# A change to a kernel

A Trainium2 kernel in raw Bass. Each change is traced through the code before it is run; then its result is given, and at the end why.

## The inputs

From the reference program:

~~~python
kernel_name = 'mk_prb_d1_jaxref_r2_836a6c'
~~~

The reference program's inputs, by name, type and shape:

~~~text
L0_attn_x: float32 [8, 1024, 512]
L0_attn_time_decay: float32 [16, 1]
L0_attn_time_first: float32 [16, 1]
L0_attn_time_mix: float32 [1, 1, 512]
L0_attn_Wk: float32 [512, 512]
L0_attn_Wv: float32 [512, 512]
L0_attn_Wr: float32 [512, 512]
L0_attn_Wo: float32 [512, 512]
L0_ffn_weight: float32 [512, 512]
L0_ffn_ln_gamma: float32 [512]
L0_ffn_ln_beta: float32 [512]
~~~

## The kernel

This version passes the check below. Parts that the changes do not touch are left out, as marked.

~~~python
from contextlib import ExitStack
import math
import concourse.bass as bass
from concourse import mybir
F32 = mybir.dt.float32
F32R = mybir.dt.float32r
ALU = mybir.AluOpType
ACT = mybir.ActivationFunctionType
AX = mybir.AxisListType
P = 128
TILE = 512
LN_EPS = 1e-5
FFN_LN_EPS = 1e-3
# ... lines 14 to 19 left out
SLOT_KINDS = ["ffn_own0", "ffn_other0", "mix_own1", "ffn_own1", "ffn_other1", "mix_next0"]
SLOTS = [(kind, ch) for kind in SLOT_KINDS for ch in range(4)]
SLOT_KINDS_B = ["ffn_other0", "ffn_own0", "mix_own1", "ffn_other1", "ffn_own1", "mix_next0"]
SLOTS_B = [(kind, ch) for kind in SLOT_KINDS_B for ch in range(4)]
STATS_ORDER = ["other0", "own1", "other1", "next0"]
FFN_AFTER = {4: "other0", 9: "own0", 16: "other1", 21: "own1"}
FFN_TILES = ["other0", "own0", "other1", "own1"]
RING = 4
FFN_ROOM = 176640
ROW_AFTER = {9: 1, 21: 0}
BANK_USES = {"A": ["attn0", "attn1"],
             "B": ["other0", "attn0", "other1", "attn1"]}
ATTN0_AFTER = 12
def mixed_decay_kernel(nc, x, constants, weights, Wf, out):
    B, T, C = x.shape
    CH = C // P
    Q = TILE // P
    HALF = B // 2
    assert (CH, Q, T // TILE, 2 * HALF) == (4, 4, 2, B)
# ... lines 39 to 42 left out
    scratch = nc.dram_tensor("attn_scratch", (HALF, T, C), F32, kind="Internal").ap()
    scratch_t = scratch.rearrange("b (t q p) c -> b t p q c", q=Q, p=P)
    ffn_in = nc.dram_tensor("ffn_input", (B, 2, CH, P, TILE), F32, kind="Internal").ap()
    inv_row = nc.dram_tensor("mix_over_ffn", (HALF, 2, TILE), F32, kind="Internal").ap()
    with ExitStack() as ctx:
        def sb(name, shape, dt=F32, align=32):
            return ctx.enter_context(nc.sbuf_tensor(name, shape, dt, align_bytes=align))
        def sem(name):
            return ctx.enter_context(nc.semaphore(name))
        bnst = sb("bn_stats", [P, Q, 6])
        mv = sb("mean_var", [P, 2, Q, 2])
        st = sb("stat_work", [P, 6, Q])
        own = sb("own_stats", [P, 2, 4, Q])
        names = ["k", "v", "r", "o"]
        WH = {n: sb(f"w{n}_hi", [P, CH, C], F32R) for n in names}
        WL = {n: sb(f"w{n}_lo", [P, CH, C], F32R) for n in names}
        WQ = sb("w_ternary", [P, CH, C], F32R)
        X = [sb(f"x{t}", [P, Q, C]) for t in range(2)]
        XN = sb("normed", [P, Q, C])
        ZA = sb("other", [P, Q, C])
        ZB = sb("parked", [P, Q, C])
        U = sb("evacuated", [P, RING, TILE])
        WS = sb("shifted_part", [P, 2, TILE])
        XH = [sb(f"xm_hi{t}", [P, CH, TILE], F32R) for t in range(2)]
        XL = [sb(f"xm_lo{t}", [P, CH, TILE], F32R) for t in range(2)]
# ... lines 68 to 73 stand in the diff
        RH = sb("rwkv_hi", [P, CH, TILE], F32R)
        RL = sb("rwkv_lo", [P, CH, TILE], F32R)
        BC = sb("mix_over_ffn_row", [P, TILE])
        S = sb("scans", [P, 2, TILE + 1])
# ... lines 78 to 80 left out
        tmx, gam, bet, decay, first = (cst[:, i * CH:(i + 1) * CH] for i in range(5))
        tmx1 = sb("one_minus_mix", [P, CH])
        state = sb("state", [P, CH, 2])
        last_x = sb("last_token", [P, CH])
# ... lines 85 to 90 stand in the diff
        oth = sb("other_stats", [P, 4, Q])
        am = sb("absmax", [P, 4 * CH])
        mx = sb("absmax_all", [P, 4 * CH])
        sc = sb("scalars", [P, 8])
# ... lines 95 to 97 left out
        KVR = ctx.enter_context(nc.psum_tensor("kvr", [P, 3, TILE], F32))
        OUT = ctx.enter_context(nc.psum_tensor("out_banks", [P, Q, C], F32))
        TB = ctx.enter_context(nc.psum_tensor("transposed", [P, TILE], F32))
# ... lines 101 to 103 left out
        s_oth = sem("other_loaded")
# ... lines 105 to 126 left out
        act_ls = sem("act_ln_sums")
        act_y = sem("act_quotient")
        act_rh = sem("act_rwkv_hi")
        act_u = sem("act_evacuated")
# ... lines 131 to 136 stand in the diff
        dve_w = sem("dve_w_lo")
        dve_q = sem("dve_quantise")
        dve_min = sem("dve_k_clamped")
        dve_kv = sem("dve_kv")
# ... lines 141 to 148 left out
        dve_bn = sem("dve_bn_stats")
        dve_mv = sem("dve_mean_var")
        dve_out = sem("dve_out_banks_added")
        dve_s = sem("dve_scalars")
        pool_id = sem("pool_ident")
        pool_step = sem("pool_steps")
# ... lines 155 to 168 stand in the diff
            return n if ph == "P" else CH + len(SLOTS) * b + n
        def is_virtual(n):
            return SLOTS[n][0].startswith("ffn_own")
        def pe_slots_before(b, ph, n):
            if ph == "P":
                return n
            per_batch = sum(not is_virtual(k) for k in range(len(SLOTS)))
            return CH + per_batch * b + sum(not is_virtual(k) for k in range(n))
        def virtual_before(b, n):
            return 2 * CH * b + sum(is_virtual(k) for k in range(n))
        def ffn_stores_before(b, n):
            return 2 * b + sum(kind.startswith("ffn_own") for kind, _ in SLOTS[n % RING:n:RING])
        def mixes_before(b, n):
            return 2 * CH * (b - HALF) + sum(kind.startswith("mix") for kind, _ in SLOTS_B[:n])
        def splits_before(b, ph, n):
            if ph == "P":
                return n
            if ph == "A":
                return CH + 2 * CH * b + sum(kind.startswith("mix") for kind, _ in SLOTS[:n])
            return CH + 2 * CH * HALF + len(SLOTS) * (b - HALF) + n
        def is_split(ph, n):
            return ph != "A" or SLOTS[n][0].startswith("mix")
        def slot_of(ph, n):
            return ("mix_next0", n) if ph == "P" else (SLOTS_B if ph == "B" else SLOTS)[n]
        def first_slot(kind, ph="A"):
            return (SLOTS_B if ph == "B" else SLOTS).index((kind, 0))
        def normed_count(b, ph, kind):
            if ph == "A":
                return 2 * b + ["mix_own1", "mix_next0"].index(kind) + 1
            return 2 * HALF
        def stats_number(b, ph, tile):
            if ph == "A":
# ... lines 201 to 207 stand in the diff
            before = Q * BANK_USES[ph].index(what)
            if ph == "A":
                return 2 * Q * b + before
            return 2 * Q * HALF + 4 * Q * (b - HALF) + before
        def slot_ahead(g, is_last):
            return None if is_last and SLOTS[g][0] == "mix_next0" else g
        def ahead_of_part2(n):
            return n is not None and (n + 1 == len(SLOTS) or "mix" in SLOTS[n][0] or "mix" in SLOTS[n + 1][0])
# ... lines 216 to 224 left out
        RAW = {"k": ZB[:, :, :], "v": X[1][:, :, :], "r": KV[:, :, :, :].rearrange("p a b n -> p (a b) n"),
# ... lines 226 to 228 left out
        def _(sp):
            def load_weight(n):
                i = names.index(n)
                sp.dma_start(RAW[n], weights[i].rearrange("(i p) c -> p i c", p=P)).then_inc(s_w[i], 16)
            sp.dma_start(cst[:, :], constants).then_inc(s_small, 16)
            for q in range(Q):
                sp.dma_start(X[0][:, q, :], x_t[0, 0][:, q, :]).then_inc(s_xq[q], 16)
            for n in "kvr":
                load_weight(n)
            sp.dma_start(ZA[:, :, :], x_t[HALF, 0]).then_inc(s_oth, 16)
# ... lines 239 to 241 left out
            sp.dma_start(X[1][:, :, :], x_t[0, 1]).then_inc(s_x[1], 16)
            def store_ffn_input(b, n):
                kind, ch = SLOTS[n]
                bb = b + HALF if "other" in kind else b
                sp.wait_ge(act_u, slots_before(b, "A", n) + 1)
                if "other" in kind:
# ... lines 248 to 254 left out
            def load_mix_input(b, t):
                sp.dma_start(XN[:, :, :], ffn_in[b, t].rearrange("c p n -> p c n")).then_inc(s_mix, 16)
                sp.dma_start(BC[:, :], inv_row[b - HALF, t].rearrange("(o n) -> o n", o=1)
                             .to_broadcast([P, TILE])).then_inc(s_bc, 16)
            def batch_a(b, is_last=False):
                for n in range(7):
                    store_ffn_input(b, n)
                sp.wait_ge(pe_t, pe_slots_before(b, "A", first_slot("ffn_other0") + CH))
                sp.dma_start(ZA[:, :, :], x_t[b + HALF, 1]).then_inc(s_oth, 16)
# ... lines 264 to 267 left out
                sp.dma_start(scratch_t[b, 0], X[0][:, :, :]).then_inc(s_xst[0], 16)
                store_ffn_input(b, 13)
                sp.wait_ge(s_xst[0], 16 * b + 16)
                sp.dma_start(X[0][:, :, :], x_t[b + 1, 0]).then_inc(s_x[0], 16)
                for n in range(14, 19):
                    store_ffn_input(b, n)
                if not is_last:
                    sp.wait_ge(pe_t, pe_slots_before(b, "A", first_slot("ffn_other1") + CH))
                    sp.dma_start(ZA[:, :, :], x_t[b + HALF + 1, 0]).then_inc(s_oth, 16)
                store_ffn_input(b, 19)
                store_row(b, 1)
                if is_last:
# ... lines 280 to 285 left out
                    sp.wait_ge(pe_t, pe_slots_before(b, "A", first_slot("ffn_other1") + CH))
                    for ch in range(CH):
                        sp.dma_start(ZA[:, ch, :], ffn_in[0, 0, ch]).then_inc(s_fld[ch], 16)
                    sp.wait_ge(pe_t, pe_slots_before(b, "A", len(SLOTS)))
                    sp.wait_ge(dve_x, splits_before(b, "A", len(SLOTS)) - 1)
                    load_mix_input(HALF, 1)
                sp.wait_ge(dve_out, BANKS + bank_use(b, "A", "attn1") + Q)
                sp.dma_start(scratch_t[b, 1], X[1][:, :, :]).then_inc(s_xst[1], 16)
# ... lines 294 to 299 left out
                sp.dma_start(X[1][:, :, :], x_t[b + 1, 1]).then_inc(s_x[1], 16)
# ... lines 301 to 303 left out
            def load_ffn_input(b, what, ch):
# ... lines 305 to 307 left out
                sp.wait_ge(act_u, slots_before(before, "B", first_slot(f"ffn_{last}", "B") + ch) + 1)
                sp.dma_start(ZA[:, ch, :], ffn_in[bb, int(what[-1]), ch]).then_inc(s_fld[ch], 16)
            def batch_b(b, is_last=False):
# ... lines 311 to 313 left out
                sp.wait_ge(dve_out, BANKS + bank_use(b, "B", "other0") + Q)
# ... lines 315 to 319 left out
                if not is_last:
                    sp.wait_ge(pool_v, mixes_before(b, first_slot("mix_own1") + CH))
                    load_mix_input(b + 1, 0)
                sp.wait_ge(dve_out, BANKS + bank_use(b, "B", "attn0") + Q)
                sp.dma_start(out_t[b, 0], X[0][:, :, :]).then_inc(s_xst[0], 16)
                load_ffn_input(b, "own1", 0)
                sp.wait_ge(s_xst[0], 16 * b + 16)
                if not is_last:
                    sp.dma_start(X[0][:, :, :], x_t[b + 1, 0]).then_inc(s_x[0], 16)
                for ch in range(1, CH):
                    load_ffn_input(b, "own1", ch)
                sp.wait_ge(dve_out, BANKS + bank_use(b, "B", "other1") + Q)
# ... lines 332 to 335 left out
                if not is_last:
                    sp.wait_ge(pool_v, mixes_before(b, len(SLOTS)))
                    load_mix_input(b + 1, 1)
                if is_last:
                    for q in range(Q):
                        sp.wait_ge(dve_out, BANKS + bank_use(b, "B", "attn1") + q + 1)
                        sp.dma_start(out_t[b, 1][:, q, :], X[1][:, q, :]).then_inc(s_xst[1], 16)
                else:
                    sp.wait_ge(dve_out, BANKS + bank_use(b, "B", "attn1") + Q)
                    sp.dma_start(out_t[b, 1], X[1][:, :, :]).then_inc(s_xst[1], 16)
# ... lines 346 to 348 left out
                sp.wait_ge(s_xst[1], 16 * b + (16 * Q if is_last else 16))
                if not is_last:
                    sp.dma_start(X[1][:, :, :], x_t[b + 1, 1]).then_inc(s_x[1], 16)
# ... lines 352 to 358 left out
        def _(pe):
            pe.sem_inc(pe_g, CREDIT)
            pe.sem_inc(pe_row, 2)
            pe.sem_inc(pe_rw, BANKS - 1)
            pe.sem_inc(pe_ah, CH)
# ... lines 364 to 371 left out
            for normed in (pool_xn, act_xn):
                pe.wait_ge(normed, CREDIT)
# ... lines 374 to 383 left out
            def slot(b, ph, n):
                kind, ch = slot_of(ph, n)
                pe.wait_ge(act_u, slots_before(b, ph, {4: 0, 5: 0, 16: 12, 17: 12}.get(n, n - 1)))
# ... lines 387 to 390 left out
                if n % CH == 0:
# ... lines 392 to 394 left out
                    else:
                        for normed in (pool_xn, act_xn):
                            pe.wait_ge(normed, CREDIT + normed_count(b, ph, kind))
                transpose_slot(b, ph, n, ZA if "other" in kind else XN)
            def project(b, ph, g):
# ... lines 400 to 404 left out
                pe.wait_ge((act_k, dve_kv, act_r)[m], CREDIT + CHUNKS * b + c)
                for ch in range(CH):
                    if j == 0 and m == 0:
                        slot0 = first_slot("mix_own1") if t == 1 else -CH
                        pe.wait_ge(dve_lo, RING + slots_before(b, ph, slot0 + ch) + 1)
# ... lines 410 to 415 left out
            def attn_out(b, ph, t):
                first_bank = bank_use(b, ph, f"attn{t}")
                pe.wait_ge(dve_w, 4 * CH)
                for j in range(CH):
                    pe.wait_ge(dve_rl, RING + CHUNKS * b + 4 * t + j + 1)
                    for q in range(Q):
                        if j == 0 and ph == "A":
                            pe.wait_ge(dve_out, first_bank + q + 1)
                            if q == 0:
                                pe.wait_ge(act_row, 2 * b + 2 + t)
                            if q == Q - 1:
                                pe.wait_ge(act_u, slots_before(b, ph, len(SLOTS) - 1 if t else ATTN0_AFTER))
# ... lines 428 to 437 left out
            def ffn_out(b, what):
                own_tile = what.startswith("own")
                first_bank = bank_use(b, "B", f"attn{what[-1]}" if own_tile else what)
                start_slot = first_slot(f"ffn_{what}", "B")
                pe.wait_ge(act_q, CH)
                for ch in range(CH):
                    pe.wait_ge(dve_lo, RING + slots_before(b, "any", start_slot + ch) + 1)
# ... lines 445 to 455 left out
            def batch(b, ph, is_last=False, is_first=False):
                for g in range(GROUPS):
                    n = slot_ahead(g, is_last)
# ... lines 459 to 482 left out
            batch(B - 1, "B", is_last=True)
        @block.scalar
        def _(act):
# ... lines 486 to 491 stand in the diff
            def evacuate(b, ph, n):
                kind, ch = slot_of(ph, n)
                bank = slot_bank(ph, n)
                m = slots_before(b, ph, n)
# ... lines 496 to 502 stand in the diff
                if mix and ph != "P":
                    act.wait_ge(dve_x, splits_before(b, ph, n) - (1 if ph == "B" else 2 if n % CH else 0))
                r = n % RING
                if ph == "A":
                    act.wait_ge(s_fst[r], 16 * ffn_stores_before(b, n))
                if mix and ph == "B":
                    act.wait_ge(pool_v, mixes_before(b, n) + 1)
                    nc.scalar.activation(WS[:, n % 2, :], U[:, r, :], ACT.Copy,
                                         scale=tmx1[:, ch:ch + 1]).then_inc(act_u, 1)
                elif mix:
                    if ph != "P":
                        nc.scalar.activation(Y[:, ch, :], bank, ACT.Copy)
                        nc.scalar.activation(U[:, r, :], bank, ACT.Copy, scale=tmx[:, ch:ch + 1])
                    nc.scalar.activation(shifted(ph, n), bank, ACT.Copy,
                                         scale=tmx1[:, ch:ch + 1]).then_inc(act_u, 1)
                elif ph == "A":
                    if "other" in kind:
# ... lines 520 to 522 left out
                    nc.scalar.activation(U[:, r, :], Y[:, ch, :] if virtual else bank, ACT.Identity,
                                         bias=bet[:, ch:ch + 1],
                                         scale=gam[:, ch:ch + 1]).then_inc(act_u, 1)
                else:
                    act.wait_ge(s_fld[ch], 16 * (CH * (b - HALF) + FFN_TILES.index(kind[4:]) + 1))
                    if "other" in kind:
                        nc.scalar.activation(U[:, r, :], ZA[:, ch, :], ACT.Copy,
                                             scale=sc[:, 2:3]).then_inc(act_u, 1)
                    else:
                        nc.scalar.activation(U[:, r, :], ZA[:, ch, :], ACT.Identity, bias=betb[:, ch:ch + 1],
                                             scale=gamb[:, ch:ch + 1]).then_inc(act_u, 1)
            def high_part(b, ph, n):
# ... lines 535 to 538 left out
                if kind.startswith("mix"):
                    t = int(kind[-1])
                    if kind == "mix_own1":
                        act.wait_ge(pe_g, CREDIT + GROUPS * b)
                    elif ph != "P":
                        act.wait_ge(pe_g, CREDIT + GROUPS * b + GROUPS // 2)
                    dst = XH[t][:, ch, :]
                else:
                    t = kind[-1]
                    if kind.startswith("ffn_own") and ch == CH - 1:
                        act.wait_ge(pe_out, bank_use(b, ph, f"other{t}") + Q)
                    else:
                        before = {"ffn_other0": 0, "ffn_own0": CH, "ffn_other1": 2 * CH - 1,
                                  "ffn_own1": 3 * CH - 1}[kind]
# ... lines 553 to 558 stand in the diff
                    tile, dst, src, stats = f"other{t}", ZA, ZA, oth
                else:
                    tile, dst, src, stats = ("own1" if t else "next0"), XN, X[t], own[:, t]
                ffn = kind.startswith("ffn")
                i = stats_number(b, ph, tile)
                act.wait_ge(pool_step, STEPS + steps_before(i, ph) + (OTHER_STEPS if "other" in kind else MIX_STEPS))
                for q in ACT_CHUNKS:
                    last = nc.scalar.activation(dst[:, q, :], src[:, q, :], ACT.Identity,
                                                bias=stats[:, 2 * ffn + 1, q:q + 1],
                                                scale=stats[:, 2 * ffn, q:q + 1])
                last.then_inc(act_za if "other" in kind else act_xn, 1)
            NORMALISE_AT = {2: "ffn_other0", 6: "mix_own1", 14: "ffn_other1", 18: "mix_next0"}
            def weight_hi(n):
                act.wait_ge(s_w[names.index(n)], 16)
# ... lines 573 to 575 left out
            nc.scalar.activation(first[:, :], first[:, :], ACT.Exp)
            nc.scalar.activation(decay[:, :], decay[:, :], ACT.Exp).then_inc(act_c, 1)
            act.wait_ge(act_c, 1)
            nc.scalar.activation(decay[:, :], decay[:, :], ACT.Exp, scale=-1.0).then_inc(act_c, 1)
            act.wait_ge(pool_step, STEPS + MIX_STEPS)
            for q in ACT_CHUNKS:
                last = nc.scalar.activation(XN[:, q, :], X[0][:, q, :], ACT.Identity,
                                            bias=own[:, 0, 1, q:q + 1], scale=own[:, 0, 0, q:q + 1])
# ... lines 584 to 591 left out
            for ch in range(CH):
                last = nc.scalar.activation(Y[:, ch, :], first_banks[ch], ACT.Copy)
            last.then_inc(act_first, 1)
            copy_row(0, 0, TB[:, :])
            act.wait_ge(dve_w, 3 * CH)
            def exp_k(b, c):
                act.wait_ge(pe_g, CREDIT + GROUPS * b + 3 * c + 1)
                act.wait_ge(dve_rl, CHUNKS * b + c + 1)
                nc.scalar.activation(KV[:, c % 2, 0, :], KVR[:, 0, :], ACT.Exp).then_inc(act_k, 1)
            def exp_r(b, c):
                act.wait_ge(pe_g, CREDIT + GROUPS * b + 3 * c + 3)
                nc.scalar.activation(E[:, c % 2, :], KVR[:, 2, :], ACT.Exp, scale=-1.0).then_inc(act_r, 1)
                act.wait_ge(act_r, CREDIT + CHUNKS * b + c + 1)
                nc.scalar.activation(E[:, c % 2, :], E[:, c % 2, :], ACT.Ln, bias=one_c[:, :]).then_inc(act_le, 1)
            def ln_sums(b, c):
                act.wait_ge(dve_sum, CREDIT + CHUNKS * b + c + 1)
                nc.scalar.activation(KV[:, c % 2, 0, :], KV[:, c % 2, 0, :], ACT.Ln,
                                     bias=eps_k[:, :]).then_inc(act_ls, 1)
            def quotient(b, c):
                act.wait_ge(dve_l, CHUNKS * b + c + 1)
                nc.scalar.activation(E[:, c % 2, :], E[:, c % 2, :], ACT.Exp, scale=-1.0).then_inc(act_y, 1)
            def rwkv_hi(b, ph, c):
# ... lines 614 to 619 left out
                else:
                    act.wait_ge(pe_rw, 3 * (2 * b) + CH - 1)
                    if ph == "B":
                        act.wait_ge(pe_out, bank_use(b, ph, "other0"))
                nc.scalar.activation(RH[:, j, :], KV[:, c % 2, 1, :], ACT.Copy).then_inc(act_rh, 1)
            def batch(b, ph, is_last=False, last_a=False):
                last = None
                for g in range(GROUPS):
                    c, m = divmod(g, 3)
                    n = slot_ahead(g, is_last)
# ... lines 630 to 646 left out
                    if m == 0:
                        exp_k(b, c)
                        if c:
                            ln_sums(b, c - 1)
# ... lines 651 to 656 stand in the diff
                        if c and c != CH and not hurry:
                            rwkv_hi(b, ph, c - 1)
                        if g == ATTN0_AFTER - 1:
                            high_part(b, ph, last)
# ... lines 661 to 665 left out
                elif last is not None:
                    high_part(b, ph, last)
                quotient(b, CHUNKS - 1)
                rwkv_hi(b, ph, CHUNKS - 1)
# ... lines 670 to 675 stand in the diff
                        nc.scalar.activation(WQ[:, i, :], ZB[:, i, :], ACT.Sign,
                                             bias=round_c[:, :]).then_inc(act_q, 1)
            with act.Fori(0, HALF - 1) as b:
                batch(b, "A")
            batch(HALF - 1, "A", last_a=True)
# ... lines 681 to 683 left out
            batch(B - 1, "B", is_last=True)
        @block.vector
        def _(dve):
            V = nc.vector
            dve.sem_inc(dve_kv, CREDIT)
            dve.sem_inc(dve_sum, CREDIT)
            dve.sem_inc(dve_rl, RING)
            dve.sem_inc(dve_lo, RING)
            dve.sem_inc(dve_out, BANKS)
            V.memset(eps_k[:, :], K_EPS)
            V.memset(round_c[:, :], -ROUND)
            V.memset(one_c[:, :], 1.0)
# ... lines 696 to 718 stand in the diff
                        return
                    dve.wait_ge(s_x[0], 16 * b + 16)
                    src = X[0]
# ... lines 722 to 731 stand in the diff
                r = n % RING
                dve.wait_ge(act_u, m + 1)
                if ph == "P":
                    bank, scale = first_banks[n], tmx[:, ch:ch + 1]
                    V.tensor_copy(last_x[:, ch:ch + 1], shifted(ph, n)[:, TILE - 1:TILE])
                    V.tensor_scalar(U[:, r, 0:1], bank[:, 0:1], scale, None, ALU.mult)
                    V.scalar_tensor_tensor(U[:, r, 1:TILE], bank[:, 1:TILE], scale, shifted(ph, n)[:, 0:TILE - 1],
                                           ALU.mult, ALU.add).then_inc(dve_x, 1)
                elif kind.startswith("mix") and ph == "B":
                    scale = tmx[:, ch:ch + 1]
                    if kind.endswith("0"):
                        V.tensor_copy(last_x[:, ch:ch + 1], WS[:, n % 2, TILE - 1:TILE])
                        V.tensor_scalar(U[:, r, 0:1], U[:, r, 0:1], scale, None, ALU.mult)
                    else:
                        V.scalar_tensor_tensor(U[:, r, 0:1], U[:, r, 0:1], scale, last_x[:, ch:ch + 1],
                                               ALU.mult, ALU.add)
                    V.scalar_tensor_tensor(U[:, r, 1:TILE], U[:, r, 1:TILE], scale, WS[:, n % 2, 0:TILE - 1],
                                           ALU.mult, ALU.add).then_inc(dve_x, 1)
                elif kind.startswith("mix"):
                    if kind.endswith("0"):
                        V.tensor_copy(last_x[:, ch:ch + 1], shifted(ph, n)[:, TILE - 1:TILE])
                    else:
                        V.tensor_tensor(U[:, r, 0:1], U[:, r, 0:1], last_x[:, ch:ch + 1], ALU.add)
                    V.tensor_tensor(U[:, r, 1:TILE], U[:, r, 1:TILE], shifted(ph, n)[:, 0:TILE - 1],
                                    ALU.add).then_inc(dve_x, 1)
                elif ph == "A":
                    if n == 0:
                        dve.wait_ge(dve_mx, b + 1)
                    col = n if n < first_slot("mix_own1") else n - CH
                    V.tensor_reduce(am[:, col:col + 1], U[:, r, :], AX.X, ALU.max,
# ... lines 762 to 765 left out
            def low_part(b, ph, n):
# ... lines 767 to 775 left out
                V.tensor_tensor(lo, U[:, n % RING, :], hi.bitcast(F32), ALU.subtract).then_inc(dve_lo, 1)
            def weight_lo(n, chunks=range(CH)):
                for ch in chunks:
                    dve.wait_ge(hi_w[n], ch + 1)
                    V.tensor_tensor(WL[n][:, ch, :], RAW[n][:, ch, :], WH[n][:, ch, :].bitcast(F32),
                                    ALU.subtract).then_inc(dve_w, 1)
# ... lines 782 to 789 left out
            def ternary_sum():
                dve.wait_ge(s_w[4], 16)
                V.tensor_reduce(sc[:, 0:1], ZB[:, :, :], AX.XY, ALU.add,
                                apply_absolute_value=True).then_inc(dve_q, 1)
            def quantise():
                dve.wait_ge(pool_sum, 1)
                V.tensor_scalar(sc[:, 2:3], sc[:, 1:2], 1.0 / (C * C), None, ALU.mult).then_inc(dve_s, 1)
                dve.wait_ge(dve_s, 2)
                V.tensor_scalar(sc[:, 3:4], sc[:, 2:3], FFN_EPS, None, ALU.add).then_inc(dve_s, 1)
# ... lines 799 to 801 left out
                V.tensor_scalar(ZB[:, :, :], ZB[:, :, :], sc[:, 4:5], ROUND, ALU.mult, ALU.add).then_inc(dve_q, 1)
            dve.wait_ge(act_c, 2)
            def clamp_k(b, c):
                dve.wait_ge(act_k, CREDIT + CHUNKS * b + c + 1)
                V.tensor_scalar(KV[:, c % 2, 0, :], KV[:, c % 2, 0, :], math.exp(K_CLAMP), None,
                                ALU.min).then_inc(dve_min, 1)
            def recurrence(b, c):
                t, j = divmod(c, CH)
                kv = KV[:, c % 2]
                dve.wait_ge(pe_g, CREDIT + GROUPS * b + 3 * c + 2)
                dve.wait_ge(dve_min, CHUNKS * b + c + 1)
                V.tensor_tensor(kv[:, 1, :], kv[:, 0, :], KVR[:, 1, :], ALU.mult).then_inc(dve_kv, 1)
                dve.wait_ge(dve_sum, CREDIT + CHUNKS * b + c)
# ... lines 815 to 818 left out
                dec = decay[:, j:j + 1].to_broadcast([P, TILE])
                for i in range(2):
                    if i == 1:
                        dve.wait_ge(dve_kv, CREDIT + CHUNKS * b + c + 1)
                    last = V.tensor_tensor_scan(S[:, i, 1:TILE + 1], dec, kv[:, i, :],
                                                0.0 if t == 0 else state[:, j, i:i + 1], ALU.mult, ALU.add)
                last.then_inc(dve_scan, 1)
                dve.wait_ge(dve_scan, CHUNKS * b + c + 1)
                if t == 0:
                    V.tensor_copy(state[:, j, :].rearrange("p (a o) -> p a o", o=1), S[:, :, TILE:TILE + 1])
                V.scalar_tensor_tensor(kv, kv, first[:, j:j + 1], S[:, :, 0:TILE], ALU.mult,
                                       ALU.add).then_inc(dve_sum, 1)
            def denominator(b, c):
                dve.wait_ge(act_ls, CHUNKS * b + c + 1)
                V.tensor_tensor(E[:, c % 2, :], E[:, c % 2, :], KV[:, c % 2, 0, :], ALU.add).then_inc(dve_l, 1)
            def rwkv(b, c):
                dve.wait_ge(act_y, CHUNKS * b + c + 1)
                V.tensor_tensor(KV[:, c % 2, 1, :], KV[:, c % 2, 1, :], E[:, c % 2, :], ALU.mult).then_inc(dve_rw, 1)
            def rwkv_lo(b, c):
                dve.wait_ge(act_rh, CHUNKS * b + c + 1)
                V.tensor_tensor(RL[:, c % CH, :], KV[:, c % 2, 1, :], RH[:, c % CH, :].bitcast(F32),
                                ALU.subtract).then_inc(dve_rl, 1)
            def add_out(b, ph, what, banks=None):
                use = bank_use(b, ph, what)
                t = int(what[-1])
                if what.startswith("attn"):
                    tile = X[t]
                    for normed in (pool_xn, act_xn):
                        dve.wait_ge(normed, CREDIT + (2 * HALF if ph == "B" else 2 * b + t))
                    if ph == "B":
                        dve.wait_ge(s_x[t], 16 * (b + t))
                else:
                    tile = ZB
                    dve.wait_ge(s_park, 32 * (b - HALF) + 16 * t + 16)
# ... lines 853 to 859 stand in the diff
                last = None
                for g in range(GROUPS):
                    c, m = divmod(g, 3)
                    n = slot_ahead(g, is_last)
# ... lines 864 to 872 left out
                    early = ph == "B" and g == GROUPS - 1 and not is_last
# ... lines 874 to 879 left out
                    for what, banks in (ADDS_AT.get(g, ()) if ph == "B" else ()):
# ... lines 881 to 890 left out
                    if ph == "A" and g in STATS_AT:
                        tile_stats(b, ph, STATS_AT[g], is_last)
                    if last_a and g == 21:
                        gamma()
                    if m == 0:
                        clamp_k(b, c)
                        if c:
                            denominator(b, c - 1)
# ... lines 899 to 912 stand in the diff
                    rwkv(b, CHUNKS - 1)
                    low_part(b, ph, last)
                    rwkv_lo(b, CHUNKS - 1)
# ... lines 916 to 924 left out
                    rwkv(b, CHUNKS - 1)
                    rwkv_lo(b, CHUNKS - 1)
                if last_a:
# ... lines 928 to 936 stand in the diff
                V.tensor_tensor(mx[:, :], mx[:, :], am[:, :], ALU.max).then_inc(dve_mx, 1)
            def gamma():
                largest(HALF - 1)
                dve.wait_ge(dve_mx, HALF + 1)
                V.tensor_reduce(sc[:, 5:6], mx[:, :], AX.X, ALU.max).then_inc(dve_s, 1)
            def scales():
                dve.wait_ge(pool_max, 1)
                V.scalar_tensor_tensor(sc[:, 7:8], sc[:, 6:7], 1.0 / QB, sc[:, 2:3], ALU.mult,
                                       ALU.mult).then_inc(dve_s, 1)
                dve.wait_ge(dve_s, 4)
                V.tensor_scalar(sc[:, 4:5], sc[:, 7:8], QB - FFN_EPS, None, ALU.mult)
                V.tensor_scalar(sc[:, 3:4], sc[:, 7:8], -QB + FFN_EPS, None, ALU.mult).then_inc(dve_s, 1)
# ... lines 949 to 956 stand in the diff
            with dve.Fori(HALF, B - 1) as b:
                batch(b, "B")
            batch(B - 1, "B", is_last=True)
        @block.gpsimd
        def _(pool):
            G = nc.gpsimd
            pool.sem_inc(pool_step, STEPS)
            for t in range(2):
                pool.sem_inc(s_inv[t], 16)
            G.memset(ident[:, :], 0.0).then_inc(pool_id, 1)
            pool.wait_ge(pool_id, 1)
            G.affine_select(out=ident[:, :], in_=ident[:, :], compare_op=ALU.not_equal, fill=1.0, base=0,
                            pattern=[[-1, P]], channel_multiplier=1).then_inc(pool_id, 1)
            def step(i, ph, k, instruction):
# ... lines 971 to 979 stand in the diff
                step(i, ph, 2, G.tensor_tensor(dst[:, 0, :], st[:, 0, :], half_neg[:, :], ALU.pow))
                step(i, ph, 3, G.tensor_tensor(dst[:, 1, :], st[:, 5, :], dst[:, 0, :], ALU.mult))
            def ffn_scale(i, r, dst, b, t):
                var = mv[:, r, :, 1]
                step(i, "A", 4, G.tensor_tensor(st[:, 1, :], var, dst[:, 0, :], ALU.mult))
                step(i, "A", 5, G.tensor_tensor(st[:, 2, :], st[:, 1, :], dst[:, 0, :], ALU.mult))
# ... lines 986 to 993 stand in the diff
                    last = G.tensor_scalar(dst[:, q, :], src[:, q, :], stats[:, 2 * ffn, q:q + 1],
# ... lines 995 to 1001 stand in the diff
            for ch in range(CH):
                G.tensor_copy(WH["v"][:, ch, :], RAW["v"][:, ch, :]).then_inc(hi_w["v"], 1)
            pool.wait_ge(s_w[3], 16)
            for ch in range(CH):
                G.tensor_copy(WH["o"][:, ch, :], RAW["o"][:, ch, :]).then_inc(hi_w["o"], 1)
# ... lines 1007 to 1057 stand in the diff
                if ch == 0:
                    pool.wait_ge(s_mix, 16 * tile)
                    pool.wait_ge(s_bc, 16 * tile)
                pool.wait_ge(dve_lo, slots_before(b, "B", n) + 1)
                G.tensor_tensor(U[:, n % RING, :], XN[:, ch, :], BC[:, :], ALU.mult).then_inc(pool_v, 1)
            def batch_b(b, is_last=False):
# ... lines 1064 to 1072 stand in the diff
            pool.wait_ge(dve_q, 1)
            G.partition_all_reduce(sc[:, 1:2], sc[:, 0:1], P, bass.bass_isa.ReduceOp.add).then_inc(pool_sum, 1)
            pool.wait_ge(dve_s, 1)
            G.partition_all_reduce(sc[:, 6:7], sc[:, 5:6], P, bass.bass_isa.ReduceOp.max).then_inc(pool_max, 1)
            with pool.Fori(HALF, B - 1) as b:
                batch_b(b)
            batch_b(B - 1, is_last=True)
_X, _WEIGHTS, _FFN = "L0_attn_x", ["L0_attn_Wk", "L0_attn_Wv", "L0_attn_Wr", "L0_attn_Wo"], "L0_ffn_weight"
def kernel(**inputs):
# ... lines 1082 to 1086 left out
    C = x.shape[2]
    def by_channel(a):
        return np.repeat(a.reshape(-1), C // a.size).reshape(C // P, P).T
# ... lines 1090 to 1102 left out
~~~

## The check

Each version is built for the chip and then run in the instruction-level simulator with its race detector on. The run must end, and the outputs must be finite and agree with the reference within bounds. A version can fail by a data race, a semaphore race, a deadlock, NaN or inf, wrong values, a read of memory that it has not written, or a refusal by the build. The simulator fills memory that was never written with NaN and refuses most reads of bytes that still belong to an earlier tile.

## Change 1, to the kernel above

~~~diff
--- before.py
+++ after.py
@@ -68,6 +68,7 @@
         AH = sb("ffn_hi", [P, CH, TILE], F32R)
         AL = sb("ffn_lo", [P, CH, TILE], F32R)
         Y = nc.alloc_sbuf_tensor_at("own_normed", [P, CH, TILE], F32, offset=FFN_ROOM)
+        UNUSED = nc.alloc_sbuf_tensor_at("statistics_terms", [P, 2, TILE], F32, offset=FFN_ROOM + 4 * (CH + 2) * TILE)
         RROW = nc.alloc_sbuf_tensor_at("ffn_over_mix_rows", [P, 2, TILE], F32, offset=FFN_ROOM + 4 * CH * TILE)
         KV = sb("k_and_kv", [P, 2, 2, TILE])
         E = sb("gate", [P, 2, TILE])
@@ -85,6 +86,7 @@
         half_neg = sb("minus_half", [P, Q])
         half_pos = sb("half", [P, Q])
         inv = sb("mix_over_ffn_stat", [P, 2, Q])
+        osum = sb("other_sums", [P, 2, Q])
         ratio = sb("ffn_over_mix_stat", [P, 2, Q])
         gamb = sb("gamma_beta", [P, CH])
         betb = sb("beta_beta", [P, CH])
@@ -131,6 +133,7 @@
         act_h = sem("act_hi")
         act_c = sem("act_constants")
         act_first = sem("act_first_own_copied")
+        act_osum = sem("act_other_sums")
         act_row = sem("act_ratio_row_copied")
         pe_row = sem("pe_ratio_row")
         dve_c = sem("dve_constants")
@@ -155,14 +158,14 @@
         pool_inv = sem("pool_row")
         pool_v = sem("pool_mix_input")
         pool_ratio = sem("pool_ratio_row")
-        pool_z = sem("pool_own_ffn_input")
+        dve_z = sem("dve_own_ffn_input")
         dve_past = sem("dve_past_wait")
         pool_past = sem("pool_past_wait")
         pool_xn = sem("pool_normed")
         pool_za = sem("pool_other_normed")
         pool_sum = sem("pool_weight_sum")
         pool_max = sem("pool_gamma")
-        STEPS, MIX_STEPS, OTHER_STEPS = 7, 3, 3
+        STEPS, MIX_STEPS, OTHER_STEPS, OWN_STEPS = 9, 3, 6, 7
         CREDIT = 1
         BANKS = 4
         def slots_before(b, ph, n):
@@ -201,7 +204,9 @@
                 return 4 * b + STATS_ORDER.index(tile) + 1
             return 4 * HALF + 2 * (b - HALF) + ["own1", "next0"].index(tile) + 1
         def stats_place(ph, tile):
-            return stats_number(0 if ph == "A" else HALF, ph, tile) % 2
+            return ["own1", "next0"].index(tile)
+        def dve_stats_before(b, tile):
+            return 2 * b + 2 + ["own1", "next0"].index(tile)
         def steps_before(i, ph):
             return STEPS * i if ph == "A" else STEPS * 4 * HALF + MIX_STEPS * (i - 4 * HALF)
         def bank_use(b, ph, what):
@@ -486,6 +491,7 @@
             nc.scalar.preload_act_table_set("natural_log_exp_and_others")
             act.sem_inc(act_k, CREDIT)
             act.sem_inc(act_r, CREDIT)
+            act.sem_inc(act_osum, CREDIT)
             def copy_row(k, t, bank):
                 act.wait_ge(pe_row, 2 + k + 1)
                 nc.scalar.activation(RROW[:, t, :], bank, ACT.Copy).then_inc(act_row, 1)
@@ -496,7 +502,7 @@
                 mix = kind.startswith("mix")
                 virtual = ph == "A" and is_virtual(n)
                 if virtual:
-                    act.wait_ge(pool_z, virtual_before(b, n) + 1)
+                    act.wait_ge(dve_z, virtual_before(b, n) + 1)
                 elif ph != "B":
                     act.wait_ge(pe_t, pe_slots_before(b, ph, n) + 1)
                 act.wait_ge(dve_lo, m + 1)
@@ -553,6 +559,13 @@
                         act.wait_ge(pe_ah, (4 * CH - 2) * (b - HALF) + before + ch + 1)
                     dst = AH[:, ch, :]
                 nc.scalar.activation(dst, U[:, n % RING, :], ACT.Copy).then_inc(act_h, 1)
+            def other_sums(b, t):
+                act.wait_ge(s_oth, 32 * b + 16 * t + 16)
+                for q in range(Q):
+                    for i, func in enumerate((ACT.Identity, ACT.Square)):
+                        act.wait_ge(act_osum, CREDIT + 2 * Q * (2 * b + t - 1) + 2 * q + i - 1)
+                        nc.scalar.activation(UNUSED[:, i, :], ZA[:, q, :], func, bias=ZA[:, q, 0:1], scale=-1.0,
+                                             accum_out=osum[:, i, q:q + 1]).then_inc(act_osum, 1)
             def normalise(b, ph, kind):
                 t = int(kind[-1])
                 if "other" in kind:
@@ -651,6 +664,8 @@
                             if c == CH:
                                 quotient(b, c - 1)
                                 rwkv_hi(b, ph, c - 1)
+                                if ph == "A":
+                                    other_sums(b, 1)
                     elif m == 1 and c and c != CH:
                         quotient(b, c - 1)
                     elif m == 2:
@@ -670,6 +685,8 @@
                 if ph == "A":
                     for n in (len(SLOTS) - 2, len(SLOTS) - 1):
                         high_part(b, ph, n)
+                    if not last_a:
+                        other_sums(b + 1, 0)
                 if last_a:
                     act.wait_ge(dve_q, 3)
                     for i in range(CH):
@@ -696,23 +713,23 @@
             V.memset(half_pos[:, :], 0.5)
             V.memset(half_neg[:, :], -0.5).then_inc(dve_c, 1)
             V.memset(mx[:, :], 0.0).then_inc(dve_mx, 1)
-            def stats_of(i, src, place, ph, first=False):
+            def stats_of(j, i, src, place, ph, first=False):
                 if not first:
                     dve.wait_ge(pool_step, STEPS + steps_before(i - 1, ph))
-                    dve.wait_ge(dve_mv, i)
+                    dve.wait_ge(dve_mv, j)
                 for q in range(Q):
                     if first:
                         dve.wait_ge(s_xq[q], 16)
                     last = V.bn_stats(bnst[:, q, :], src[:, q, :])
                 last.then_inc(dve_bn, 1)
-                dve.wait_ge(dve_bn, i + 1)
+                dve.wait_ge(dve_bn, j + 1)
                 dve.sem_inc(dve_past, 1)
                 for q in range(Q):
                     last = V.bn_aggr(mv[:, place, q, :], bnst[:, q, :])
                 last.then_inc(dve_mv, 1)
             dve.wait_ge(s_small, 16)
             V.tensor_scalar(tmx1[:, :], tmx[:, :], -1.0, 1.0, ALU.mult, ALU.add).then_inc(dve_c, 1)
-            stats_of(0, X[0], 0, "A", first=True)
+            stats_of(0, 0, X[0], 0, "A", first=True)
             def tile_stats(b, ph, tile, is_last):
                 if tile == "next0":
                     if is_last:
@@ -722,10 +739,7 @@
                 elif tile == "own1":
                     dve.wait_ge(s_x[1], 16 * b + 16)
                     src = X[1]
-                else:
-                    dve.wait_ge(s_oth, 32 * b + 16 * (int(tile[-1]) + 1))
-                    src = ZA
-                stats_of(stats_number(b, ph, tile), src, stats_place(ph, tile), ph)
+                stats_of(dve_stats_before(b, tile), stats_number(b, ph, tile), src, stats_place(ph, tile), ph)
             def mix_or_clip(b, ph, n):
                 kind, ch = slot_of(ph, n)
                 m = slots_before(b, ph, n)
@@ -853,7 +867,18 @@
                 for q in range(Q) if banks is None else banks:
                     dve.wait_ge(pe_out, use + q + 1)
                     V.tensor_tensor(tile[:, q, :], tile[:, q, :], OUT[:, q, :], ALU.add).then_inc(dve_out, 1)
+            def own_ffn_input(b, n):
+                kind, ch = SLOTS[n]
+                t = int(kind[-1])
+                dve.wait_ge(act_row, 2 * b + t + 1)
+                if t:
+                    dve.wait_ge(act_u, slots_before(b, "A", first_slot("mix_own1") + ch) + 1)
+                else:
+                    dve.wait_ge(act_first, 1)
+                    dve.wait_ge(act_u, slots_before(b, "A", first_slot("mix_next0") + ch - len(SLOTS)) + 1)
+                V.tensor_tensor(Y[:, ch, :], Y[:, ch, :], RROW[:, t, :], ALU.mult).then_inc(dve_z, 1)
             STATS_AT = {4: "own1", 16: "next0"}
+            OWN_FFN_AT = {10: [12], 11: [13], 12: [14, 15]}
             ADDS_AT = {5: [("other0", [0])], 6: [("other0", [1])], 7: [("other0", [2, 3])],
                        17: [("other1", [0])], 18: [("other1", [1])], 19: [("other1", [2, 3])]}
             def batch(b, ph, is_last=False, last_a=False):
@@ -899,14 +924,15 @@
                             if c == CH:
                                 rwkv(b, c - 1)
                                 rwkv_lo(b, c - 1)
-                                if ph == "A":
-                                    tile_stats(b, ph, "other1", is_last)
                                 add_out(b, ph, "attn0")
                     elif m == 1:
                         if c and c != CH:
                             rwkv(b, c - 1)
                         if c != CH - 1:
                             recurrence(b, c)
+                    if ph == "A":
+                        for n in OWN_FFN_AT.get(g, ()):
+                            own_ffn_input(b, n)
                 if ph == "A":
                     denominator(b, CHUNKS - 1)
                     rwkv_lo(b, CHUNKS - 2)
@@ -928,9 +954,11 @@
                     ternary_sum()
                     quantise()
                     scales()
+                if ph == "A" and not last_a:
+                    for ch in range(CH):
+                        own_ffn_input(b + 1, ch)
                 add_out(b, ph, "attn1")
                 if ph == "A" and not last_a:
-                    tile_stats(b + 1, ph, "other0", is_last)
                     largest(b)
             def largest(b):
                 dve.wait_ge(dve_lo, RING + slots_before(b, "A", first_slot("mix_next0")))
@@ -949,8 +977,11 @@
                 V.tensor_scalar(gamb[:, :], gam[:, :], sc[:, 2:3], None, ALU.mult)
                 V.tensor_scalar(betb[:, :], bet[:, :], sc[:, 2:3], None, ALU.mult).then_inc(dve_s, 1)
                 dve.wait_ge(dve_s, 5)
-            tile_stats(0, "A", "other0", False)
+            dve.wait_ge(s_oth, 16)
+            stats_of(1, 1, ZA, 1, "A")
             weight_lo("o")
+            for ch in range(CH):
+                own_ffn_input(0, ch)
             with dve.Fori(0, HALF - 1) as b:
                 batch(b, "A")
             batch(HALF - 1, "A", last_a=True)
@@ -971,9 +1002,9 @@
                 instruction.then_inc(pool_step, 1)
                 pool.wait_ge(pool_step, STEPS + steps_before(i, ph) + k)
                 pool.sem_inc(pool_past, 1)
-            def mix_scale(i, ph, r, dst):
+            def mix_scale(j, i, ph, r, dst):
                 mean, var = mv[:, r, :, 0], mv[:, r, :, 1]
-                pool.wait_ge(dve_mv, i + 1)
+                pool.wait_ge(dve_mv, j + 1)
                 pool.sem_inc(pool_past, 1)
                 G.tensor_scalar(st[:, 5, :], mean, -1.0, 0.0, ALU.mult, ALU.add)
                 step(i, ph, 1, G.tensor_scalar(st[:, 0, :], var, 1.0, LN_EPS, ALU.mult, ALU.add))
@@ -986,8 +1017,9 @@
                 step(i, "A", 6, G.tensor_scalar(st[:, 3, :], st[:, 2, :], 1.0, FFN_LN_EPS, ALU.mult, ALU.add))
                 pool.wait_ge(pe_row, 2 * b + t + 1)
                 pool.sem_inc(pool_past, 1)
-                step(i, "A", STEPS, G.tensor_tensor(ratio[:, t, :], st[:, 3, :], half_neg[:, :], ALU.pow))
+                step(i, "A", OWN_STEPS, G.tensor_tensor(ratio[:, t, :], st[:, 3, :], half_neg[:, :], ALU.pow))
                 pool.sem_inc(pool_ratio, 1)
+                pool.sem_inc(pool_step, STEPS - OWN_STEPS)
             def normalise(dst, src, stats, ffn, done, chunks=POOL_CHUNKS):
                 pool.sem_inc(pool_past, 1)
                 for q in chunks:
@@ -995,7 +1027,7 @@
                                            stats[:, 2 * ffn + 1, q:q + 1], ALU.mult, ALU.add)
                 last.then_inc(done, 1)
             pool.wait_ge(dve_c, 1)
-            mix_scale(0, "A", 0, own[:, 0])
+            mix_scale(0, 0, "A", 0, own[:, 0])
             normalise(XN, X[0], own[:, 0], 0, pool_xn)
             ffn_scale(0, 0, own[:, 0], 0, 0)
             pool.wait_ge(s_w[1], 16)
@@ -1007,51 +1039,46 @@
             def call(b, tile):
                 return stats_number(b, "A", tile), stats_place("A", tile)
             def mix_call(b, ph, tile):
-                return stats_number(b, ph, tile), ph, stats_place(ph, tile)
-            def other(b, tile):
-                i, r = call(b, tile)
-                t = int(tile[-1])
-                mean, var = mv[:, r, :, 0], mv[:, r, :, 1]
-                pool.wait_ge(dve_mv, i + 1)
-                pool.sem_inc(pool_past, 1)
-                G.tensor_scalar(st[:, 5, :], mean, -1.0, 0.0, ALU.mult, ALU.add)
-                step(i, "A", 1, G.tensor_scalar(st[:, 0, :], var, 1.0 + FFN_LN_EPS, LN_EPS * FFN_LN_EPS, ALU.mult,
+                return dve_stats_before(b, tile), stats_number(b, ph, tile), ph, stats_place(ph, tile)
+            def other(b, tile, first=False):
+                i, t = stats_number(b, "A", tile), int(tile[-1])
+                if first:
+                    pool.wait_ge(dve_mv, 2)
+                    pool.sem_inc(pool_past, 1)
+                    G.tensor_scalar(st[:, 5, :], mv[:, 1, :, 0], -1.0, 0.0, ALU.mult, ALU.add)
+                    step(i, "A", 1, G.tensor_scalar(st[:, 4, :], mv[:, 1, :, 1], 1.0, 0.0, ALU.mult, ALU.add))
+                    pool.sem_inc(pool_step, 2)
+                else:
+                    pool.wait_ge(act_osum, CREDIT + 2 * Q * (2 * b + t))
+                    pool.sem_inc(pool_past, 1)
+                    G.tensor_scalar(st[:, 1, :], osum[:, 1, :], 1.0 / C, 0.0, ALU.mult, ALU.add)
+                    step(i, "A", 1, G.tensor_scalar(st[:, 0, :], osum[:, 0, :], 1.0 / C, 0.0, ALU.mult, ALU.add))
+                    G.tensor_tensor(st[:, 5, :], st[:, 0, :], ZA[:, :, 0], ALU.subtract)
+                    step(i, "A", 2, G.tensor_tensor(st[:, 2, :], st[:, 0, :], st[:, 0, :], ALU.mult))
+                    step(i, "A", 3, G.tensor_tensor(st[:, 4, :], st[:, 1, :], st[:, 2, :], ALU.subtract))
+                var = st[:, 4, :]
+                step(i, "A", 4, G.tensor_scalar(st[:, 0, :], var, 1.0 + FFN_LN_EPS, LN_EPS * FFN_LN_EPS, ALU.mult,
                                                 ALU.add))
-                step(i, "A", 2, G.tensor_tensor(oth[:, 2, :], st[:, 0, :], half_neg[:, :], ALU.pow))
+                step(i, "A", 5, G.tensor_tensor(oth[:, 2, :], st[:, 0, :], half_neg[:, :], ALU.pow))
                 step(i, "A", OTHER_STEPS, G.tensor_tensor(oth[:, 3, :], st[:, 5, :], oth[:, 2, :], ALU.mult))
                 normalise(ZA, ZA, oth, 1, pool_za)
-                step(i, "A", 4, G.tensor_scalar(st[:, 1, :], var, 1.0, LN_EPS, ALU.mult, ALU.add))
-                step(i, "A", 5, G.tensor_tensor(st[:, 2, :], st[:, 1, :], half_neg[:, :], ALU.pow))
-                step(i, "A", 6, G.tensor_tensor(st[:, 3, :], st[:, 0, :], half_pos[:, :], ALU.pow))
+                step(i, "A", 7, G.tensor_scalar(st[:, 1, :], var, 1.0, LN_EPS, ALU.mult, ALU.add))
+                step(i, "A", 8, G.tensor_tensor(st[:, 2, :], st[:, 1, :], half_neg[:, :], ALU.pow))
+                step(i, "A", 9, G.tensor_tensor(st[:, 3, :], st[:, 0, :], half_pos[:, :], ALU.pow))
                 pool.wait_ge(s_inv[t], 16 * b + 16)
                 G.tensor_tensor(inv[:, t, :], st[:, 3, :], st[:, 2, :], ALU.mult).then_inc(pool_inv, 1)
-                pool.sem_inc(pool_step, STEPS - 6)
             def batch_a(b, is_last=False):
                 mix_scale(*mix_call(b, "A", "own1"), own[:, 1])
                 pool.wait_ge(pe_t, pe_slots_before(b, "A", 0))
                 normalise(XN, X[1], own[:, 1], 0, pool_xn)
                 ffn_scale(*call(b, "own1"), own[:, 1], b, 1)
-                for ch in range(CH):
-                    own_ffn_input(b, first_slot("ffn_own1") + ch)
                 other(b, "other1")
                 mix_scale(*mix_call(b, "A", "next0"), own[:, 0])
                 pool.wait_ge(pe_t, pe_slots_before(b, "A", first_slot("ffn_own1")))
                 normalise(XN, X[0], own[:, 0], 0, pool_xn)
                 ffn_scale(*call(b, "next0"), own[:, 0], b + 1, 0)
                 if not is_last:
-                    for ch in range(CH):
-                        own_ffn_input(b + 1, first_slot("ffn_own0") + ch)
                     other(b + 1, "other0")
-            def own_ffn_input(b, n):
-                kind, ch = SLOTS[n]
-                t = int(kind[-1])
-                pool.wait_ge(act_row, 2 * b + t + 1)
-                if t:
-                    pool.wait_ge(act_u, slots_before(b, "A", first_slot("mix_own1") + ch) + 1)
-                else:
-                    pool.wait_ge(act_first, 1)
-                    pool.wait_ge(act_u, slots_before(b, "A", first_slot("mix_next0") + ch - len(SLOTS)) + 1)
-                G.tensor_tensor(Y[:, ch, :], Y[:, ch, :], RROW[:, t, :], ALU.mult).then_inc(pool_z, 1)
             def mix_input(b, n):
                 kind, ch = SLOTS_B[n]
                 tile = 2 * (b - HALF) + (kind == "mix_next0") + 1
@@ -1064,9 +1091,7 @@
                 for n in range(len(SLOTS_B)):
                     if SLOTS_B[n][0] == "mix_own1" or (SLOTS_B[n][0] == "mix_next0" and not is_last):
                         mix_input(b, n)
-            for ch in range(CH):
-                own_ffn_input(0, first_slot("ffn_own0") + ch)
-            other(0, "other0")
+            other(0, "other0", first=True)
             with pool.Fori(0, HALF - 1) as b:
                 batch_a(b)
             batch_a(HALF - 1, is_last=True)
~~~

### Trace

1. Hunks, in order.
   - `UNUSED`, [P,2,512] F32, is placed at FFN_ROOM+12288. `osum`, [P,2,Q], is new.
   - `act_osum` is new, and `pool_z` becomes `dve_z`.
   - STEPS goes 7 to 9, OTHER_STEPS 3 to 6, and OWN_STEPS=7 is new.
   - `stats_place` is now fixed (own1 0, next0 1), and `dve_stats_before` is new.
   - ACT credits `act_osum`, waits on `dve_z` for virtual slots, and gains `other_sums` at c==CH and at the end of an A batch.
   - DVE `stats_of` takes j as well as i and drops the "other" tiles; `own_ffn_input` moves from Pool to DVE (g 10, 11, 12, the batch tail, before the loop).
   - Pool `mix_scale` takes j, `ffn_scale` pads `pool_step`, `other` builds statistics from `osum`, and Pool's own-FFN calls go.

2. Placement of `UNUSED`. Printed allocations before `AH`: 384 B of small tensors, 65536 for WH/WL, 8192 WQ, 16384 X, 24576 XN/ZA/ZB, 8192 U, 4096 WS, 32768 XH/XL, totalling 160128. With a 16384 B scratch and 128 B of base that is 176640 = FFN_ROOM, so AH is 176640–184832 and AL 184832–193024. Y covers AH, RROW is 184832–188928, and `UNUSED` is 188928–193024, ending exactly with AL. AH and AL serve FFN parts, which are split only in phase B (`is_split`). The last `UNUSED` write is at g=12 of batch HALF-1; DVE's AL writes come after phase-B ACT high parts counted by `act_h`, later on ACT's strict FIFO. No overlap in time follows.

3. Space. After 193024: KV 8192, E 4096, RH/RL 16384, BC 2048, S 4128 padded gives 227872. With ident 512 and cst 96 (inferred) it is about 228,500. tmx1, state, last_x 96; three constants 96 (inferred); half_neg, half_pos 64; inv 32; osum 32; ratio 32; gamb, betb 64; oth 64; am, mx 128; sc 32: about 229,150 against about 229,300. Lines 95 to 97 are left out. The growth itself is 32 B.

4. Are the `act_osum` counts right? Calls run k=2b+t from 1: `other_sums(0,1)`, then (1,0), (1,1). Before instruction (k,q,i) the value eventually reaches 1+8(k-1)+2q+i; the wait asks one less. First trip: 1+0+0-1=0, met. For q=1,i=0 it asks 2, which means both q=0,i=0 and the credit, so the earlier write of `UNUSED[:,0]` is complete. Pool waits 1+8k, the full total of call k. Both sides agree, and the last A batch skips (HALF,0) on ACT, Pool and SP alike.

5. The algebra. ACT forms x0-x; the sum/C is s=x0-mean, so `st[:,5]` = s-x0 = -mean, and E[(x0-x)²]-s² is the variance. Both match what `bn_aggr` supplied. The bias `ZA[:, q, 0:1]` is a legal [P,1] operand. Identity and Square are cheap functions; the Trainium skill puts cheap functions in every table set as filler, though it does not list Square by name there.

6. Hazards on ZA and `osum`. ACT reads ZA after `s_oth` 32b+16t+16. But for the first other tile, Pool normalises ZA in place only after all eight `act_osum`. Pool reads `ZA[:, :, 0]` before step 2, while ACT's own normalise waits for step 6. Can ACT overwrite `osum` early? The next load of ZA waits `pe_t` for the four "other" transposes, which need `pool_za`, issued after Pool's `osum` reads. Ordered.

7. `pool_step`. Own call: 3+3+1 steps, then `sem_inc` 2, total 9. Other call: nine steps. First other: step 1, +2, steps 4 to 9, total 9. The padding follows a completed step wait. Phase-B `steps_before` looks inconsistent with 9 per call, but `ph == "A" and g in STATS_AT` keeps DVE's phase B from using it.

8. `dve_mv` and `mv` slots. j: 0 first, 1 other0(0), then 2b+2 own1, 2b+3 next0; batch 0 gives 2, 3 and batch 1 gives 4, 5. own1(b), i=4b+2, waits 9+9(4b+1): calls 0..4b are finished, which includes own1(b-1)=4b-2, and for b=0 call 0, the earlier reader of place 0. next0 waits for calls up to 4b+2, covering next0(b-1) and the first other0 in place 1.

9. `own_ffn_input` on DVE. Slots 12..15 run at g=10, 11, 12, 12; slots 0..3 of b+1 at the tail; slots 0..3 of batch 0 before the loop. That is the order `virtual_before` counts. Could DVE block itself? `mix_or_clip(12)` needs `act_u` of slot 12, which needs `dve_z` from g=10; slot 13 from g=11; slot 14 at g=14 from g=12. Every producer lies earlier on DVE, if the left-out clip for slot n stands at g=n. g=10 waits `act_row` 2b+2, whose chain is Pool ratio, PE row, ACT copy after slot 9; the printed part contains no later DVE work.

10. At g=12 DVE passes `add_out(attn0)` first. PE's attn_out asks `act_u` at slots_before(12), i.e. slots up to 11, so it does not need `dve_z` of 14. ACT's `other_sums(b,1)` needs only the ZA load, gated by slots 4–7. At the tail `act_u` asks slot 20+ch of b and `act_row` 2b+3; ACT then waits for ZA gated by slots 16–19, before that point. No cycle in the printed lines; the PE and ACT loop bodies are partly left out.

11. Y and RROW hazards. ACT's next write to Y or RROW follows a virtual evacuation that waited `dve_z`. DVE's write follows `act_u` and, at the start, `act_first`.

12. Which waits left Pool with the removed block? Waits on `act_u` and `act_row`. Does Pool now rewrite `own` or `oth` while ACT still reads them? ACT's normalise at g=2 and 6 precedes `other_sums(b,1)` at g=12; g=14 and 18 precede the tail call; Pool waits on those `act_osum` totals before rewriting `oth`, and before the next `own` rewrite. XN stays guarded by `pe_t`.

13. Weighing. The riskiest new access is the `osum` rewrite together with the `oth` rewrite after Pool's waits were dropped; `pool.wait_ge(act_osum, CREDIT + 2 * Q * (2 * b + t))` and the `s_oth` chain close it. What remains is a thin space margin and unseen loop lines (deadlock). The forecast is a pass.

Verdict before the run: it passes the check (chance of passing: 79 in 100).

### Result

The version passed the check. It also gave the right result on a Trainium2 chip.

## Why change 1 passed

A near version failed with a data race:

~~~text
RaceCondition: Single-core race (core 0)
WRITE(statistics_terms_50) without proper synchronization with prior op WRITE(statistics_terms_50) which is Activation instruction #87, but this WRITE is only synchronized with Activation instructions through #86.
Prior Instruction I-3372 : ACT Activation wait:S[act_other_sums]>=R[Activation_tmp_3367] out=[dt.float32@statistics_terms_50_set+512:[[1024, 128], [1, 512]], dt.float32@other_sums_set+4:[[8, 128], [1, 1]]] in=[dt.float32@other_set:[[2048, 128], [1, 512]], dt.float32@other_set:[[2048, 128], [1, 1]], -1, 0] func=ActivationFunctionType.Square  update:S[act_other_sums]++1
[cut]
~~~

From that version to this one:

~~~diff
--- before.py
+++ after.py
@@ -564,5 +564,5 @@
                 for q in range(Q):
                     for i, func in enumerate((ACT.Identity, ACT.Square)):
-                        act.wait_ge(act_osum, 1 + 2 * Q * (2 * b + t - 1) + 2 * q - 1)
+                        act.wait_ge(act_osum, CREDIT + 2 * Q * (2 * b + t - 1) + 2 * q + i - 1)
                         nc.scalar.activation(UNUSED[:, i, :], ZA[:, q, :], func, bias=ZA[:, q, 0:1], scale=-1.0,
                                              accum_out=osum[:, i, q:q + 1]).then_inc(act_osum, 1)
~~~

The tightest spot is the scratch write in `other_sums`. `UNUSED` has two halves, each rewritten once per `q`, and nothing reads them.

Before instruction (q, i) of call k = 2b+t, all earlier ones done puts `act_osum` at 1+8(k-1)+2q+i. The wait `CREDIT + 2 * Q * (2 * b + t - 1) + 2 * q + i - 1` asks one less, so all but the immediately preceding one are complete. The previous writer of the same half is two instructions back, so it is covered. For q=1, i=1 it asks 8(k-1)+3, which includes the Square of q=0. Across calls, k=2, q=0, i=0 asks 8, which includes instruction q=3, i=0 of call 1.

The near version lacked `+ i`. At i=1 it asked 8(k-1)+2q, while the Square of q-1 is complete only at 8(k-1)+2q+1. The message shows this: a Square writing `statistics_terms_50_set+512` is prior op #87, and the new write is synchronized only through #86.

The deciding rule, which the message bears out: between two ACT instructions queue order alone does not order an overwrite of the same bytes, so a wait or an explicit drain must cover the earlier write. Whether the near version would harm a chip was not run.

The trace in hindsight. Step 4 decided it, with the right relation: the wait "asks one less" than the value reached when all earlier instructions are complete. It worked only i=0 cases; the near version failed at i=1, which the general formula covers, giving 2q+1 after 8(k-1).

Step 1 says too broadly that `stats_of` drops the "other" tiles: `stats_of(1, 1, ZA, 1, "A")` still takes the first one, as step 8 counts. Step 12's list of lost waits omits `pool.wait_ge(act_first, 1)`, which now stands in the DVE copy of `own_ffn_input`.

Step 3 guessed sizes for left-out allocations, and step 2 a base of 128 B. Steps 9 and 10 rested on partly printed PE, ACT and DVE loops. The pass settles the doubts about space and deadlock for this build, and the chip run agrees on the result.

To carry over. When a scratch buffer has alternating halves on one engine, compute the semaphore wait for each half separately, across call boundaries too, and confirm that it covers the last writer of that same half.
